# A change to a kernel

A Trainium2 kernel in raw Bass. Each change is traced through the code before it is run; then its result is given, and at the end why.

## The inputs

From the reference program:

~~~python
kernel_name = 'mk_decoder_preln_d1_seqx_r4_b1fb13'
~~~

The reference program's inputs, by name, type and shape:

~~~text
x: float32 [16, 128, 512]
ctx_2048: float32 [16, 128, 512]
mask_BxS2_ik0: int32 [16, 128]
L0_attn_Wqkv: float32 [512, 1536]
L0_attn_bqkv: float32 [1536]
L0_attn_Wo: float32 [512, 512]
L0_attn_bo: float32 [512]
L0_xattn_Wq: float32 [512, 512]
L0_xattn_bq: float32 [512]
L0_xattn_Wk: float32 [512, 512]
L0_xattn_bk: float32 [512]
L0_xattn_Wv: float32 [512, 512]
L0_xattn_bv: float32 [512]
L0_xattn_Wo: float32 [512, 512]
L0_xattn_bo: float32 [512]
L0_xattn_ln_gamma: float32 [512]
L0_xattn_ln_beta: float32 [512]
L0_xattn_residual_scale: float32 []
L0_ffn_gate_weight: float32 [64, 512]
L0_ffn_Wg: float32 [64, 352, 512]
L0_ffn_Wu: float32 [64, 352, 512]
L0_ffn_Wd: float32 [64, 512, 352]
L0_ffn_Sg: float32 [704, 512]
L0_ffn_Su: float32 [704, 512]
L0_ffn_Sd: float32 [512, 704]
~~~

## The kernel

This version passes the check below. Parts that the changes do not touch are left out, as marked.

~~~python
import concourse.bass as bass
from concourse import mybir
import math
from contextlib import ExitStack
F32 = mybir.dt.float32
F32R = mybir.dt.float32r
BF16 = mybir.dt.bfloat16
F16 = mybir.dt.float16
I32 = mybir.dt.int32
U32 = mybir.dt.uint32
ALU = mybir.AluOpType
ACT = mybir.ActivationFunctionType
AX = mybir.AxisListType.X
P = 128
BATCH, SEQ, H = 16, 128, 512
# ... lines 16 to 19 left out
SCALE = float(HD) ** -0.5
LN_EPS = 1e-5
LANES = 2
E, TOPK, GROUPS, TOPG = 64, 6, 8, 3
GSIZE = E // GROUPS
CAP = 192
SLOTS = E * CAP
# ... lines 27 to 47 left out
        at = 0
# ... lines 49 to 56 left out
        self.eng, self.sem, self.n = eng, sem, 0
    def link(self, ins):
        self.n += 1
        ins.then_inc(self.sem, 1)
        self.eng.wait_ge(self.sem, self.n)
# ... lines 62 to 72 left out
        one, two = self_extra(t)
# ... lines 74 to 87 left out
def self_phase(nc, x_in, pieces, bqkv, bo, out_x, stage, ident, kept, ctx_in, bk, bq, ahead_pieces, early):
    with ExitStack() as ctx:
        def sb(name, shape, dt=F32):
            return ctx.enter_context(nc.sbuf_tensor("s_" + name, shape, dt))
        def pb(name):
            return ctx.enter_context(nc.psum_tensor("s_" + name, [P, 512], F32))
        sems = []
        def sem(name):
            sems.append(nc.alloc_semaphore("s_" + name))
            return sems[-1]
# ... lines 98 to 288 left out
        def _(pool):
# ... lines 290 to 295 left out
            def constants():
# ... lines 297 to 300 left out
                chain.link(pool.tensor_scalar(bias_qk[:, 0:KC], bias_qk[:, 0:KC], SCALE, None, ALU.mult))
                pool.memset(mark[:], 0.0).then_inc(s_const, 1)
            def inv_std(t):
                pool.wait_ge(s_var, t + 1)
                chain.link(pool.tensor_tensor(rstd[t % 2][:], mv[t % 2][:, 1:2], eps[:], ALU.add))
                pool.tensor_tensor(rstd[t % 2][:], rstd[t % 2][:], minus_half[:], ALU.pow).then_inc(s_rstd, 1)
            def residual(t):
# ... lines 308 to 310 left out
                pool.tensor_tensor(xb[t % 2][:], xr[t % 2][:], bias_out[:], ALU.add).then_inc(s_xb, 1)
# ... lines 312 to 323 left out
            def ctx_lo(m):
                pool.wait_ge(s_ch, m + 1)
                cols = slice(m % XQ * P, (m % XQ + 1) * P)
                pool.tensor_tensor(xT[0][1][:, :, cols], ctx_stage(m), xT[0][0][:, :, cols].bitcast(F32),
                                   ALU.subtract).then_inc(s_cl, 1)
            def cross_inv_std(m):
                pool.wait_ge(s_cvar, m + 1)
                chain.link(pool.tensor_tensor(cx_rstd[m % 2][:], cx_mv[m % 2][:, 1:2], eps[:], ALU.add))
# ... lines 332 to 341 left out
            for t in range(BATCH):
# ... lines 343 to 357 left out
                if t == 13:
                    pool.wait_ge(s_bk, 32)
                    pool.tensor_scalar(kept["bias_q"][:], kept["bias_q"][:], SCALE, None, ALU.mult).then_inc(s_bqs, 1)
# ... lines 361 to 511 left out
        def _(dve):
# ... lines 513 to 523 left out
            def normed(t):
# ... lines 525 to 527 left out
                dve.tensor_scalar(xn[t % 2][:], x_sb[t % XQ][:], mv[t % 2][:, 0:1], rstd[t % 2][:, 0:1], ALU.subtract,
                                  ALU.mult).then_inc(s_xn, 1)
            def x_lo(t):
                cols = slice(t % XQ * P, (t % XQ + 1) * P)
# ... lines 532 to 536 left out
            def mask(t, j):
# ... lines 538 to 542 left out
                dve.tensor_reduce(nmax[:, j, :], prb[:, j, :, :], AX, ALU.max, negate=True).then_inc(s_max, 1)
            def v_out(t):
# ... lines 545 to 548 left out
                dve.tensor_tensor(v_sb[t % 2][:], pj[bank_of(use)][:], bias_v[:], ALU.add).then_inc(s_pr[bank_of(use)], 1)
# ... lines 550 to 557 left out
            def cross_x_lo(m):
                hi, lo = xT[1]
                cols = slice(m * P, (m + 1) * P)
# ... lines 561 to 568 left out
            def row_sums(t):
                for j in range(HPC):
                    dve.wait_ge(s_exp, HPC * t + j + 1)
                    ins = dve.tensor_reduce(rsum[:, j, :], prb[:, j, :, :], AX, ALU.add)
# ... lines 573 to 576 left out
            def attn_out(t):
# ... lines 578 to 581 left out
                dve.tensor_tensor(attn[:], ex[0][:], rb[:], ALU.mult).then_inc(s_er[0], 1)
            def output(t):
# ... lines 584 to 588 left out
                dve.tensor_tensor(x1[t % 2][:], pj[bank_of(use)][:], xb[t % 2][:], ALU.add).then_inc(s_pr[bank_of(use)], 1)
# ... lines 590 to 645 left out
        def _(pe):
# ... lines 647 to 660 left out
            def project_qk(q, i):
                out = fill(("qk", q, i))
                hi, lo = xT[q % 2]
                cols = slice(i * P, (i + 1) * P)
# ... lines 665 to 668 left out
            def project_v(t):
                out = fill(("v", t))
                hi, lo = xT[t // XQ % 2]
                toks = slice(t % XQ * P, (t % XQ + 1) * P)
# ... lines 673 to 676 left out
            def unit(use):
# ... lines 678 to 689 left out
                cols = slice(i * P, (i + 1) * P)
# ... lines 691 to 708 left out
            def scores(t):
                q, toks = t // XQ, slice(t % XQ * P, (t % XQ + 1) * P)
# ... lines 711 to 715 left out
                for c in range(KC):
                    for j in range(HPC):
                        r = slice(j * HD, (j + 1) * HD)
# ... lines 719 to 793 left out
CROSS_GROUPS = ((0, 1), (1, 3), (3, 5), (5, 7), (7, 9), (9, 11), (11, 13), (13, 15), (15, 16))
PAIR = 2
MS = 704
FULL = MS // P
HALF = MS - FULL * P
SCN = FULL + 1
# ... lines 800 to 804 left out
COPIED = 4
# ... lines 806 to 827 left out
def group_steps(g):
    last = CROSS_GROUPS[g][1] - 1
# ... lines 830 to 848 left out
def cross_phase(nc, x_in, ctx_in, pieces, vecs, out_x, stage, kept, early, route, ident, shared):
    with ExitStack() as ctx:
        def sb(name, shape, dt=F32):
            return ctx.enter_context(nc.sbuf_tensor("c_" + name, shape, dt))
        def pb(name):
            return ctx.enter_context(nc.psum_tensor("c_" + name, [P, 512], F32))
        sems = []
        def sem(name):
            sems.append(nc.alloc_semaphore("c_" + name))
            return sems[-1]
# ... lines 859 to 862 left out
        NG = len(CROSS_GROUPS)
# ... lines 864 to 890 left out
        iota_cap = sb("iota_cap", [P, CAP], F16)
# ... lines 892 to 906 left out
        late_entry = kept["qkT"][0][:, 0:KC, :].rearrange("p k n -> p (k n)")[:, 0:(PAIR + 1) * TOPK * CAP // 2].bitcast(
            F16).rearrange("p (k s) -> p k s", s=CAP)
# ... lines 909 to 934 left out
        entry = sb("entry", [P, PAIR * TOPK, CAP], F16)
# ... lines 936 to 949 left out
        tidf = ring(sb, "tidf", 2, [P, PAIR, 8])
# ... lines 951 to 953 left out
        posk = ring(sb, "posk", 2, [P, PAIR * TOPK])
        posm = sb("posm", [P, PAIR * TOPK])
        lmax = sb("lmax", [E, PAIR])
        lpos = sb("lpos", [E, PAIR])
        lnew = sb("lnew", [E, 1])
        last_tok = sb("last_tok", [E, 1])
# ... lines 960 to 972 left out
        s_xt, s_xh, s_xl = sem("xnT_in_psum"), sem("xT_hi_ready"), sem("xT_lo_ready")
        s_ch, s_cl = sem("ctx_hi_ready"), sem("ctx_lo_ready")
        s_pj = sem("projection_in_psum")
        s_pr = ring(sem, "projection_read", 2)
        s_er = ring(sem, "exchange_read", 2)
        s_sc, s_exp, s_clip = sem("scores_in_psum"), sem("exp_ready"), sem("scores_bounded")
        s_sum, s_rinv, s_rb = sem("sums_in_psum"), sem("rinv_ready"), sem("rinv_in_psum")
        s_pv, s_ah, s_al = sem("pv_in_psum"), sem("attnT_hi_ready"), sem("attnT_lo_ready")
        s_xb = sem("residual_ready")
        s_var2, s_fac, s_x3 = sem("delta_var_ready"), sem("delta_factor_ready"), sem("x3_ready")
        s_var3, s_rstd3, s_xf = sem("x3_var_ready"), sem("x3_rstd_ready"), sem("xf_ready")
        s_st, s_stf = ring(sem, "x3_stored", 2), ring(sem, "xf_stored", 2)
        s_aw = sem("attn_ready")
        s_ft, s_fh, s_fl = sem("xfT_in_psum"), sem("xfT_hi_ready"), sem("xfT_lo_ready")
        s_lg, s_lm = sem("logits_in_psum"), sem("logit_max_ready")
        s_choice, s_pos, s_posr = sem("choice_ready"), sem("positions_in_psum"), sem("positions_read")
# ... lines 989 to 994 stand in the diff
        s_fhi, s_flo = sem("shared_weight_hi"), sem("shared_weight_lo")
        s_fp, s_fr = sem("shared_unit_in_psum"), sem("shared_unit_read")
        s_fg = sem("shared_gate_ready")
        s_fm, s_fst = sem("shared_hidden_ready"), sem("shared_hidden_stored")
        s_dve, s_pool = sem("dve_step"), sem("pool_step")
        def split_piece(n):
            t, k, _, m = pieces[n][1]
            hi, lo = (wo, gate)[t]
            return (hi[:, k, :], lo[:, k, :]), m
        def final_T(t):
            if t // QT != AHEAD:
                return fT[0][:], fT[1][:]
            cols = slice(t % QT * P, (t % QT + 1) * P)
            return fq[0][:, :, cols], fq[1][:, :, cols]
        def shared_weight(i):
            w = (fg, fu)[i % 2]
# ... lines 1011 to 1019 left out
        def group_of(t):
            return [g for g, (a, b) in enumerate(CROSS_GROUPS) if a <= t < b][0]
# ... lines 1022 to 1028 left out
        def _(sp):
# ... lines 1030 to 1048 left out
            def store_xf(t):
                sp.wait_ge(s_xf, t + 1)
                sp.dma_start(route["xf"][t * P:(t + 1) * P, :], xf[t % 2]).then_inc(s_stf[t % 2], 16)
# ... lines 1052 to 1061 left out
            sp.dma_start(imask[:], route["mask"]).then_inc(s_mask, 16)
# ... lines 1063 to 1075 left out
                    if t < BATCH:
                        load_xr(t)
                for m in cross_fresh(t):
                    if m + XR < BATCH:
                        load_x(m + XR)
                for m in cross_context(t):
                    if m >= 2 * XQ + 2:
                        load_ctx(m)
                if t >= 2:
                    store_xf(t - 2)
                if t == 11:
                    sp.wait_ge(s_pj, filled(("q", QUADS - 1, KC - 1)))
                    load_shared(range(0, FIRST_LOADS))
                if t == 12:
                    load_shared(range(FIRST_LOADS, INNER))
            for c in range(SCN):
                sp.wait_ge(s_fm, c + 1)
# ... lines 1093 to 1098 stand in the diff
        @block.gpsimd
        def _(pool):
            chain = Steps(pool, s_pool)
            lk = chain.link
            lk(pool.memset(minus_half[:], -0.5))
            lk(pool.memset(eps[:], LN_EPS))
            def inv_std(m):
                pool.wait_ge(s_var, m - XQ + 1)
                lk(pool.tensor_tensor(rstd[m % XR][:], mv[m % XR][:, 1:2], eps[:], ALU.add))
                lk(pool.tensor_tensor(rstd[m % XR][:], rstd[m % XR][:], minus_half[:], ALU.pow))
                pool.tensor_scalar(nmr[m % XR][:], mv[m % XR][:, 0:1], rstd[m % XR][:, 0:1], -1.0, ALU.mult,
                                   ALU.mult).then_inc(s_rstd, 1)
            def context_lo(m):
                cols = slice(m % XQ * P, (m % XQ + 1) * P)
                pool.wait_ge(s_ch, context_count(m))
                pool.wait_ge(s_pj, filled(("v", m - XQ)))
                pool.tensor_tensor(cT[1][:, :, cols], ctx_sb[m % 2].rearrange("p (k s) -> p k s", k=KC),
                                   cT[0][:, :, cols].bitcast(F32), ALU.subtract).then_inc(s_cl, 1)
            def residual(t):
                pool.wait_ge(s_xr[t % 2], 16 * (t // 2 + 1))
                pool.tensor_tensor(xb[t % 2], xb[t % 2], beta[:], ALU.add).then_inc(s_xb, 1)
# ... lines 1120 to 1125 left out
                pool.wait_ge(s_er[0], exchanged(0, ("xf", t)))
                hi, lo = final_T(t)
                pool.tensor_tensor(lo, final_raw.rearrange("p (k s) -> p k s", k=KC), hi.bitcast(F32),
                                   ALU.subtract).then_inc(s_fl, 1)
            def delta_factor(t):
                pool.wait_ge(s_var2, t + 1)
                lk(pool.tensor_tensor(fac[:], mv2[:, 1:2], eps_rs[:], ALU.add))
                pool.tensor_tensor(fac[:], fac[:], minus_half[:], ALU.pow).then_inc(s_fac, 1)
            def final_rstd(t):
                pool.wait_ge(s_var3, t + 1)
                if t:
                    pool.wait_ge(s_xf, t)
                lk(pool.tensor_tensor(rstd3[:], mv3[:, 1:2], eps[:], ALU.add))
                lk(pool.tensor_tensor(rstd3[:], rstd3[:], minus_half[:], ALU.pow))
                pool.tensor_scalar(nmr3[:], mv3[:, 0:1], rstd3[:, 0:1], -1.0, ALU.mult, ALU.mult).then_inc(s_rstd3, 1)
            def shared_lo(i):
# ... lines 1142 to 1147 stand in the diff
                    pool.wait_ge(s_pr[bank_of(use)], emptied(use))
                else:
                    pool.wait_ge(s_fr, min(2 * c + 2, INNER) - EARLY)
                if c < COPIED:
                    pool.wait_ge(s_fg, c + 1)
                if c == FULL:
                    pool.wait_ge(s_fm, c)
                rows = slice(0, P) if c < FULL else slice(HALF, P)
                pool.tensor_tensor(f_hid[c][rows, :], f_hid[c][rows, :], f_up[c][rows, :], ALU.mult).then_inc(s_fm, 1)
            def constants():
                lk(pool.memset(pick[:], 0.0))
                lk(pool.affine_select(out=pick[:], in_=pick[:], pattern=[[-1, KC], [1, HD]],
                                      compare_op=ALU.not_equal, fill=1.0 + PROB_EPS, base=0, channel_multiplier=0))
                lk(pool.memset(pick[:, 0, KC:HD], 1.0))
                lk(pool.memset(spread[:], 0.0))
                lk(pool.affine_select(out=spread[:], in_=spread[:], pattern=[[-1, KC], [-HD, HPC], [0, HD]],
                                      compare_op=ALU.not_equal, fill=1.0, base=0, channel_multiplier=1))
                pool.memset(mark[:], 0.0).then_inc(s_pick, 1)
                lk(pool.iota(iota8[:], pattern=[[1, GROUPS]], base=0, channel_multiplier=0,
                             allow_small_or_imprecise_dtypes=True))
                lk(pool.iota(iota64[:], pattern=[[1, E]], base=0, channel_multiplier=0,
                             allow_small_or_imprecise_dtypes=True))
                lk(pool.memset(all_ones[:], 1.0))
                lk(pool.affine_select(out=before_me[:], in_=all_ones[:], pattern=[[1, P]],
                                      compare_op=ALU.is_gt, fill=0.0, base=0, channel_multiplier=-1))
                lk(pool.iota(diag_pos[:], pattern=[[1, P]], base=1, channel_multiplier=0,
                             allow_small_or_imprecise_dtypes=True))
                lk(pool.affine_select(out=diag_pos[:], in_=diag_pos[:], pattern=[[1, P]],
                                      compare_op=ALU.is_equal, fill=0.0, base=0, channel_multiplier=-1))
                lk(pool.memset(chosen[:, PAIR, :], 0.0))
                lk(pool.memset(count[:], 0.0))
                lk(pool.memset(last_tok[:], 0.0))
                lk(pool.memset(route["table"][:], 0.0))
                lk(pool.iota(iota_cap[:], pattern=[[1, CAP]], base=0, channel_multiplier=0,
                             allow_small_or_imprecise_dtypes=True))
                lk(pool.iota(token[:], pattern=[[P, BATCH]], base=0, channel_multiplier=1,
                             allow_small_or_imprecise_dtypes=True))
                lk(pool.iota(minus_token[:], pattern=[[-P, BATCH]], base=0, channel_multiplier=-1,
                             allow_small_or_imprecise_dtypes=True))
                lk(pool.iota(tbase[:], pattern=[[P, BATCH]], base=-1, channel_multiplier=0,
                             allow_small_or_imprecise_dtypes=True))
                pool.wait_ge(s_vec, 16 * len(vecs[3:]))
                lk(pool.tensor_scalar(rs[:], rs[:], 0.0, RES_MAX, ALU.max, ALU.min))
                lk(pool.tensor_tensor(rs[:], rs[:], rs[:], ALU.mult))
# ... lines 1192 to 1201 left out
                units = SHARED_SPLITS.get(t - 1, ())
                for i in units[0:2]:
                    shared_lo(i)
                if t >= LAST:
                    final_lo(t - 2)
                for i in units[2:4]:
                    shared_lo(i)
                for m in cross_context(t):
                    context_lo(m)
                for m in cross_fresh(t + 1):
                    inv_std(m)
                if t >= 1:
                    delta_factor(t - 1)
            final_rstd(BATCH - 2)
            attn_lo(BATCH - 1)
            residual(BATCH - 1)
# ... lines 1218 to 1226 stand in the diff
                (hi, _), m = split_piece(n)
                if n < KC:
                    act.wait_ge(early["wo"], 16 * KC)
                else:
                    act.wait_ge(s_stage[n % STAGES], 16)
                act.activation(hi, stage[:, n % STAGES, 0:m], ACT.Copy).then_inc(s_hi, 1)
            def context_hi(m):
                cols = slice(m % XQ * P, (m % XQ + 1) * P)
                act.wait_ge(s_c[m % 2], 16 * ((m - 2 * XQ) // 2 + 1))
                act.wait_ge(s_pj, filled(("v", m - XQ)))
                act.activation(cT[0][:, :, cols], ctx_sb[m % 2].rearrange("p (k s) -> p k s", k=KC),
                               ACT.Copy).then_inc(s_ch, 1)
            def x_hi(m):
                cols = slice(m % XQ * P, (m % XQ + 1) * P)
                act.wait_ge(s_xt, m - XQ + 1)
                if m >= 2 * XQ:
# ... lines 1243 to 1282 left out
            def attn_hi(t):
                if t < 0:
                    act.wait_ge(s_bvb, 1)
# ... lines 1286 to 1300 left out
            def table_entries(g, i):
                a, b = CROSS_GROUPS[g]
                act.wait_ge(s_posk, g + 1)
                if g == NG - 2:
# ... lines 1305 to 1307 left out
                rows = late_entry if g == NG - 2 else entry
                for k in range(i * TOPK, (i + 1) * TOPK):
                    act.activation(rows[:, k, :], iota_cap[:], ACT.Abs, bias=posk[g % 2][:, k:k + 1], scale=-1.0).then_inc(s_far, 1)
# ... lines 1311 to 1322 left out
            def shared_out(i):
                if i < EARLY:
                    use = ("f", i)
                    act.wait_ge(s_pj, filled(use))
                    bank, read = pj[bank_of(use)], s_pr[bank_of(use)]
                else:
                    act.wait_ge(s_fp, i - EARLY + 1)
                    bank, read = shared_bank(i), s_fr
                c = i // 2
                if i == INNER - 1:
                    act.activation(f_hid[c][HALF:P, :], bank[0:HALF, :], ACT.Silu)
                    act.activation(f_up[c][HALF:P, :], bank[HALF:P, :], ACT.Copy).then_inc(read, 1)
                elif i % 2 == 0:
                    act.activation(f_hid[c], bank[:], ACT.Copy if c < COPIED else ACT.Silu).then_inc(read, 1)
                else:
                    act.activation(f_up[c], bank[:], ACT.Copy).then_inc(read, 1)
            def shared_gate(c):
                if 2 * c < EARLY:
                    use = ("f", 2 * c)
                    act.wait_ge(s_pr[bank_of(use)], emptied(use))
                else:
                    act.wait_ge(s_fr, 2 * c + 1 - EARLY)
                act.activation(f_hid[c], f_hid[c], ACT.Silu).then_inc(s_fg, 1)
            def route_exp(t):
                g = group_of(t)
                act.wait_ge(s_lm, t + 1)
                if g >= 2:
                    act.wait_ge(s_choice, g - 1)
# ... lines 1351 to 1359 stand in the diff
                units = cross_units(t)
                fresh = cross_fresh(t)
                late = [u for u in (cross_units(t - 1)[2:3] if t else []) if u[0] == "q" and u[2] == 0]
                if t == 1:
                    for n in range(KC, len(pieces)):
                        split_hi(n)
                if t >= 1:
                    rinv_out(t - 1)
                exps(t, 0)
                for u in late:
                    unit_out(u)
                if t >= 1:
                    attn_hi(t - 1)
                if t >= 2:
                    final_norm(t - 2)
                for i in EARLY_UNITS.get(t, ())[0:1]:
                    shared_out(i)
# ... lines 1377 to 1385 left out
                for i in EARLY_UNITS.get(t, ())[1:2]:
                    shared_out(i)
                for m in cross_context(t):
                    context_hi(m)
                for g in range(NG - 3):
                    for i in range(CROSS_GROUPS[g][1] - CROSS_GROUPS[g][0]):
# ... lines 1392 to 1403 left out
                    shared_hi(i)
            rinv_out(BATCH - 1)
            shared_out(4)
            attn_hi(BATCH - 1)
            final_norm(BATCH - 2)
            final_hi(BATCH - 2)
            table_entries(NG - 3, 0)
            route_exp(BATCH - 2)
            final_norm(BATCH - 1)
            shared_out(5)
            final_hi(BATCH - 1)
            shared_out(6)
            table_entries(NG - 3, 1)
            shared_out(7)
            route_exp(BATCH - 1)
            for c in range(COPIED):
# ... lines 1420 to 1427 stand in the diff
            chain = Steps(dve, s_dve)
            link = chain.link
            def step_aside():
                dve.memset(scratch[:], 0.0)
            def split_lo(n):
                (hi, lo), m = split_piece(n)
                dve.wait_ge(s_hi, n + 1)
                dve.tensor_tensor(lo, stage[:, n % STAGES, 0:m], hi.bitcast(F32), ALU.subtract).then_inc(s_lo, 1)
            def attn_lo(t):
                dve.wait_ge(s_ah, t + 2)
                dve.tensor_tensor(aT[1][:].rearrange("p c s -> p (c s)"), attn[:],
                                  aT[0][:].rearrange("p c s -> p (c s)").bitcast(F32), ALU.subtract).then_inc(s_al, 1)
            def small_constants():
                dve.wait_ge(s_mask, 16)
                link(dve.tensor_scalar(attend[:], imask[:], 0.5, None, ALU.is_gt))
                dve.tensor_scalar(not_bias[:], attend[:], 1.0, CLIP, ALU.subtract, ALU.mult).then_inc(s_att, 1)
            def delta_eps():
                dve.wait_ge(s_const, 1)
                link(dve.reciprocal(eps_rs[:], rs[:]))
                link(dve.tensor_scalar(eps_rs[:], eps_rs[:], LN_EPS, None, ALU.mult))
# ... lines 1448 to 1455 left out
            def x_lo(m):
                cols = slice(m % XQ * P, (m % XQ + 1) * P)
# ... lines 1458 to 1472 left out
            def attn_out(t):
# ... lines 1474 to 1476 left out
                dve.tensor_tensor(attn[:], ex[0][:], rb[:], ALU.mult).then_inc(s_er[0], 1)
            def values_bias():
# ... lines 1479 to 1481 left out
                dve.tensor_tensor(bias_out[:], pj[bank_of(use)][:], bias_out[:], ALU.add).then_inc(s_pr[bank_of(use)], 1)
                dve.wait_ge(s_pr[bank_of(use)], emptied(use))
            def output(t):
                use = ("o", t)
                dve.wait_ge(s_pj, filled(use))
                dve.tensor_tensor(dlt, pj[bank_of(use)][:], bias_out[:], ALU.add).then_inc(s_pr[bank_of(use)], 1)
# ... lines 1488 to 1491 left out
            def delta(t):
                dve.wait_ge(s_fac, t + 1)
                link(dve.scalar_tensor_tensor(dlt, dlt, mv2[:, 0:1], gamma[:], ALU.subtract, ALU.mult))
# ... lines 1495 to 1497 left out
                dve.scalar_tensor_tensor(x3[t % 2][:], dlt, fac[:, 0:1], xb[t % 2], ALU.mult, ALU.add).then_inc(s_x3, 1)
# ... lines 1499 to 1507 left out
            def route_max(t):
                dve.wait_ge(s_lg, t + 1)
                dve.tensor_reduce(lneg[:, t:t + 1], ex[0][:, 0:E], AX, ALU.max, negate=True).then_inc(s_lm, 1)
            def rank_experts(g):
                a, b = CROSS_GROUPS[g]
# ... lines 1513 to 1517 left out
                link(dve.tensor_tensor(pr, pr, lsum[:, a:b].unsqueeze(2).broadcast_to([P, n, E]), ALU.mult))
                link(dve.tensor_reduce(gmax[:, 0:n, :].rearrange("p t g -> p (t g)"), grouped, AX, ALU.max))
# ... lines 1520 to 1531 left out
                link(ins)
                for i in range(n):
                    ins = dve.tensor_reduce(gmask[:, i, :], gone[:, i, :, :].rearrange("p k g -> p g k"), AX, ALU.add)
                link(ins)
                link(dve.tensor_tensor(grouped, grouped, gmask[:, 0:n, :].rearrange("p t g -> p (t g)").unsqueeze(2)
                                       .broadcast_to([P, n * GROUPS, GSIZE]), ALU.mult))
            def choose_experts(g):
                a, b = CROSS_GROUPS[g]
                n = b - a
                pr = prob[g % 2]
                hot = onehot[g % 2]
                link(dve.memset(pause[:], 0.0))
                step_aside()
                for i in range(n):
                    ins = dve.max(top[:, i, :], pr[:, i, :])
                link(ins)
                step_aside()
# ... lines 1549 to 1554 stand in the diff
                if g >= 2:
                    dve.wait_ge(s_tab, g - 1)
                for i in range(n):
                    ins = dve.tensor_tensor(hot[:, i * TOPK * E:(i + 1) * TOPK * E].rearrange("p (k e) -> p k e", k=TOPK),
                                            iota64[:].unsqueeze(1).broadcast_to([P, TOPK, E]),
                                            tidf[g % 2][:, i, 0:TOPK].unsqueeze(2).broadcast_to([P, TOPK, E]), ALU.is_equal)
                link(ins)
                with nc.allow_low_precision(reason="zeros and a single one are summed"):
                    for i in range(n):
                        ins = dve.tensor_reduce(chosen[:, PAIR - n + i, :], onehot[g % 2][:, i * TOPK * E:(i + 1) * TOPK * E
                                                                                          ].rearrange("p (k e) -> p e k", k=TOPK),
                                                AX, ALU.add)
                    ins.then_inc(s_choice, 1)
            def place_tokens(g):
                a, b = CROSS_GROUPS[g]
                n = b - a
                m = slice(0, n * TOPK)
                dve.wait_ge(s_pos, g + 1)
                dve.tensor_reduce(lmax[:, 0:n], sc[0][0:E, 1, 0:n * P].rearrange("p (t s) -> p t s", s=P), AX, ALU.max)
                link(dve.tensor_tensor(posn[:, 0:n, :], sc[0][:, 0, 0:n * E].rearrange("p (t e) -> p t e", e=E),
                                       count[:].unsqueeze(1).broadcast_to([P, n, E]), ALU.add))
                dve.tensor_tensor(count[:], sc[0][:, 0, n * E:(n + 1) * E], count[:], ALU.add).then_inc(s_posr, 1)
                for i in range(n):
                    part = slice(i * TOPK * E, (i + 1) * TOPK * E)
                    ins = dve.tensor_tensor(counted[:, part].rearrange("p (k e) -> p k e", k=TOPK),
                                            onehot[g % 2][:, part].rearrange("p (k e) -> p k e", k=TOPK),
                                            posn[:, i, :].unsqueeze(1).broadcast_to([P, TOPK, E]), ALU.mult)
# ... lines 1582 to 1587 stand in the diff
                g = NG - 1
                dve.wait_ge(s_posk, g + 1)
                dve.wait_ge(s_pj, len(proj_use))
                for k in range(TOPK):
                    ins = dve.tensor_scalar(late_entry[:, PAIR * TOPK + k, :], iota_cap[:], posk[g % 2][:, k:k + 1],
                                            token[:, BATCH - 1:BATCH], ALU.is_equal, ALU.mult)
                ins.then_inc(s_late, 1)
            def keep_slots(g):
                a, b = CROSS_GROUPS[g]
                n = b - a
# ... lines 1598 to 1603 stand in the diff
                dve.scalar_tensor_tensor(posm[:, m].rearrange("p (t k) -> p t k", k=TOPK), tidf[g % 2][:, 0:n, 0:TOPK],
                                         float(CAP), posm[:, m].rearrange("p (t k) -> p t k", k=TOPK), ALU.mult, ALU.add)
                link(dve.tensor_reduce(lnew[:], lpos[:, 0:n], AX, ALU.max))
                dve.tensor_copy(route["slot"][:, cols], posm[:, m])
                dve.tensor_tensor(last_tok[:], last_tok[:], lnew[:], ALU.max)
            def enter_names(g):
                dve.wait_ge(s_tab, g + 1)
                dve.tensor_tensor(route["table"][:, 0:CAP], sc[1][0:E, 0, 0:CAP], route["table"][:, 0:CAP],
                                  ALU.add).then_inc(s_tabr, 1)
            norm_stats(XQ)
            small_constants()
            dve.wait_ge(s_bv, 16)
            dve.tensor_copy(attn[:].rearrange("p (c s) -> p c s", c=KC),
                            bias_v[:].unsqueeze(2).broadcast_to([P, KC, P])).then_inc(s_bvb, 1)
            for t in range(BATCH):
                fresh = cross_fresh(t)
                choosing, placing, entering = ([g for g in range(NG) if group_steps(g)[s] == t] for s in range(3))
# ... lines 1621 to 1626 left out
                if t == 0:
                    dve.wait_ge(s_bvb, 1)
# ... lines 1629 to 1661 left out
            one, two, three = range(NG - 3, NG)
# ... lines 1663 to 1674 left out
            rank_experts(three)
            choose_experts(three)
            keep_slots(two)
            place_tokens(three)
            last_entries()
            keep_slots(three)
            enter_names(three)
            dve.wait_ge(s_tabr, NG - 2)
            link(dve.tensor_copy(route["table"][:, CAP - 1:CAP], last_tok[:]))
            dve.tensor_copy(route["table"][:, CAP:CAP + P - REST], route["table"][:, 0:P - REST])
        @block.tensor
        def _(pe):
# ... lines 1687 to 1694 left out
            def unit(use):
                out = fill(use)
                if use[0] == "v":
                    t = use[1]
                    toks = slice(t % XQ * P, (t % XQ + 1) * P)
# ... lines 1700 to 1702 left out
                else:
# ... lines 1704 to 1710 left out
                    cols = slice(i * P, (i + 1) * P)
# ... lines 1712 to 1718 left out
            def scores(t):
                q, toks = t // XQ, slice(t % XQ * P, (t % XQ + 1) * P)
# ... lines 1721 to 1727 left out
                placed, entered = ([g for g in range(NG) if group_steps(g)[s] < t] for s in (1, 2))
# ... lines 1729 to 1732 left out
                for c in range(KC):
                    for j in range(HPC):
                        r = slice(j * HD, (j + 1) * HD)
# ... lines 1736 to 1805 left out
            def positions(t, g):
                a, b = CROSS_GROUPS[g]
                n = b - a
                pe.wait_ge(s_choice, g + 1)
                if t < BATCH:
                    pe.wait_ge(s_clip, 2 * t + 1)
                elif g:
                    pe.wait_ge(s_posr, g)
                out = sc[0][:, 1, :]
                for i in range(n):
                    pe.matmul(out[0:E, i * P:(i + 1) * P], chosen[:, PAIR - n + i, :], diag_pos[:], start=True, stop=True)
                out = sc[0][:, 0, :]
                pe.matmul(out[:, 0:(n + 1) * E], before_me[:], chosen[:, PAIR - n:PAIR + 1, :].rearrange("p t e -> p (t e)"),
                          start=True, stop=False)
                for i in range(n):
                    ins = pe.matmul(out[:, (i + 1) * E:(n + 1) * E].rearrange("p (t e) -> p t e", e=E), all_ones[:],
                                    chosen[:, PAIR - n + i, :].unsqueeze(1).broadcast_to([P, n - i, E]), start=False,
                                    stop=i == n - 1)
                ins.then_inc(s_pos, 1)
            def table_part(t, g):
                a, b = CROSS_GROUPS[g]
                out = sc[1][0:E, 0, 0:CAP]
                late = g >= NG - 2
                if g == NG - 1:
# ... lines 1830 to 1834 left out
                if g:
                    pe.wait_ge(s_tabr, min(g, NG - 3))
                hot = onehot[g % 2]
                for k in range((b - a) * TOPK):
                    row = late_entry[:, (g - NG + 2) * PAIR * TOPK + k, :] if late else entry[:, k, :]
                    ins = pe.matmul(out, hot[:, k * E:(k + 1) * E], row, start=k == 0 and not late,
                                    stop=k == (b - a) * TOPK - 1 and g not in (NG - 3, NG - 2))
                ins.then_inc(s_tab, 1)
            for t in range(BATCH):
# ... lines 1844 to 1852 left out
                for g in range(NG):
                    if group_steps(g)[1] == t:
                        positions(t, g)
# ... lines 1856 to 1859 left out
                for g in range(NG):
# ... lines 1861 to 1880 left out
                    pe.wait_ge(s_const, 1)
                sums(t)
                attend_v(t)
            one, two, three = range(NG - 3, NG)
            shared_unit(4)
            widen(BATCH - 1)
            positions(BATCH, one)
            table_part(BATCH, one - 1)
            turn_final(BATCH - 2)
            project_out(BATCH - 1)
            logits(BATCH - 2)
            shared_unit(5)
            shared_unit(6)
            turn_final(BATCH - 1)
            shared_unit(7)
            logits(BATCH - 1)
# ... lines 1897 to 1905 stand in the diff
REST = CAP - P
XP = ((1, 0, 0, 128), (2, 1, 0, 64), (3, 1, 64, 64), (3, 0, 0, 128))
XPN = len(XP)
COLS = LANES * CAP // P
SHARED_LOADS = 16 * (3 + FULL + 2)
class Pair:
    def __init__(self, n, odd, uses):
        self.n, self.odd, self.uses = n, odd, uses
    def next(self):
        return Pair(self.n + 1, 1 - self.odd, self.uses + self.odd)
    def last(self):
        return Pair(self.n - 1, 1 - self.odd, self.uses - 1 + self.odd)
def pair(n):
    return Pair(n, n % 2, n // 2)
def two_pairs(i):
    return Pair(2 * i + 1, 1, i), Pair(2 * i + 2, 0, i + 1)
# ... lines 1922 to 1925 left out
def expert_programs(nc, sems, wg_in, wu_in, wd_in, xf, table, y_out, ident, shared_in, shared_raw, shared_loaded, ahead):
    turns = E // 2
    mine = Programs()
    with ExitStack() as ctx:
        def sb(name, shape, dt=F32):
            return ctx.enter_context(nc.sbuf_tensor("e_" + name, shape, dt))
        def pb(name):
            return ctx.enter_context(nc.psum_tensor("e_" + name, [P, 512], F32))
        def sem(name):
            sems.append(nc.alloc_semaphore("e_" + name))
            return sems[-1]
        def two(make, name, *a):
            return [make(f"{name}{b}", *a) for b in range(2)]
        shared_raw[:] = [sb("shared_g", [P, KC, MS + HALF]), sb("shared_u", [P, KC, FULL * P]), sb("shared_d", [P, SCN, H])]
# ... lines 1940 to 1948 left out
        h_raw = [two(sb, f"h_raw{p}_", [P, 3, CAP]) for p in range(2)]
        raw_d.append(two(sb, "raw_d1_", [P, 3, H]))
        names = sb("names", [P, E * CAP // P], U32)
# ... lines 1952 to 1958 left out
        low = two(sb, "low", [P, 2, CAP])
        total = sb("total", [P, 3, 2, CAP])
# ... lines 1961 to 1996 left out
        def sync(sp):
# ... lines 1998 to 2011 left out
            def store_main(g, b):
                e = 2 * g.n + b
                sp.wait_ge(s_ym, e + 1)
                sp.dma_start(y_out[bass.ds(e * CAP, P), :], y_main[b][:]).then_inc(s_stm[b], 16)
            def store_rest(g):
                sp.wait_ge(s_yr, g.n + 1)
                for b in range(2):
                    sp.dma_start(y_out[bass.ds((2 * g.n + b) * CAP + P, REST), :], y_rest[b * REST:(b + 1) * REST, :]
# ... lines 2020 to 2054 left out
        def gpsimd(pool):
            def gather(g, part):
# ... lines 2057 to 2062 left out
                if not isinstance(n, int):
                    pool.tensor_tensor(carry[:], xones[:], xones[:], ALU.mult)
# ... lines 2065 to 2101 left out
        def scalar(act):
# ... lines 2103 to 2109 left out
            def d_hi(g, b, part):
# ... lines 2111 to 2115 left out
                rows, cs = ((P, slice(0, 2)), (96, slice(2, 3)))[part]
# ... lines 2117 to 2121 left out
            def low_part(g, b, c):
                n, m = MCH[c][1], (b + c) % 2
                act.wait_ge(s_gu, 3 * (2 * g.n + b) + c + 1)
                act.activation(low[m][0:n], gu[m][0:n, :, CAP:2 * CAP], ACT.Copy).then_inc(s_low, 1)
# ... lines 2126 to 2186 left out
        def vector(dve):
# ... lines 2188 to 2195 left out
            def sums(g, b, c):
                n, m = MCH[c][1], (b + c) % 2
                dve.wait_ge(s_low, 3 * (2 * g.n + b) + c + 1)
                dve.tensor_tensor(total[0:n, c], gu[m][0:n, :, 0:CAP], low[m][0:n], ALU.add).then_inc(s_sum, 1)
            def hidden(g, b, c):
# ... lines 2201 to 2203 left out
                dve.tensor_tensor(h, total[0:n, c, 1, :], h, ALU.mult).then_inc(s_mul, 1)
# ... lines 2205 to 2262 left out
        def tensor(pe):
# ... lines 2264 to 2271 left out
            def gate_up(g, b):
# ... lines 2273 to 2275 left out
                toks = slice(b * CAP, (b + 1) * CAP)
                for c, (m, n) in enumerate(MCH):
                    if not (isinstance(g.n, int) and 3 * e + c < 2):
                        pe.wait_ge(s_sum, 3 * e + c - 1)
                    for w, bank in ((wg, gu[(b + c) % 2][:, 0]), (wu, gu[(b + c) % 2][:, 1])):
                        for k in range(KC):
                            pe.matmul(bank[0:n, 0:2 * CAP], w[b][0][:, k, m:m + n], xT[:, :, k, toks], start=k == 0,
                                      stop=False)
                            ins = pe.matmul(bank[0:n, 0:CAP], w[b][1][:, k, m:m + n], xT[:, 0, k, toks], start=False,
# ... lines 2285 to 2297 left out
            def down_rest(g):
# ... lines 2299 to 2303 left out
                for c, (_, n) in enumerate(MCH):
                    for b in range(2):
                        ins = pe.matmul(dn_rest[b * REST:(b + 1) * REST, :], h_raw[g.odd][b][0:n, c, P:CAP],
# ... lines 2307 to 2336 left out
def shared_buffers(nc, ctx):
    def sb(name, shape, dt=F32):
        return ctx.enter_context(nc.sbuf_tensor("h_" + name, shape, dt))
# ... lines 2340 to 2342 left out
def shared_programs(nc, sems, mine, own, raw, loaded, xf, x3, y_in, out, weight, slot, ident, experts, ahead_hidden):
# ... lines 2344 to 2346 left out
    with ExitStack() as ctx:
        def sb(name, shape, dt=F32):
            return ctx.enter_context(nc.sbuf_tensor("h_" + name, shape, dt))
        def pb(name):
            return ctx.enter_context(nc.psum_tensor("h_" + name, [P, 512], F32))
        def unused(n):
            ctx.enter_context(nc.sbuf_tensor(f"h_unused{n}_{len(sems)}", [P, n // 4], F32))
        def sem(name):
            sems.append(nc.alloc_semaphore("h_" + name))
            return sems[-1]
# ... lines 2357 to 2359 left out
        for half in (1, 0):
            sg[half] = sb(f"sg_{half}", [P, KC, MS + HALF], F32R)
            su[half] = sb(f"su_{half}", [P, KC, FULL * P], F32R)
            sd[half] = sb(f"sd_{half}", [P, SCN, H], F32R)
# ... lines 2364 to 2376 left out
        raw_hid = sb("raw_hidden", [P, SCN, QT * P])
# ... lines 2378 to 2399 left out
        for c in range(SCN):
            for src, w in ((raw_g, sg), (raw_u, su))[0:2 if c < FULL else 1]:
                m = slice(c * P, (c + 1) * P)
# ... lines 2403 to 2405 left out
        low_rows, high_rows = slice(0, HALF), slice(HALF, P)
# ... lines 2407 to 2413 left out
    def load_xf(sp, p):
        rows = slice(order[p] * QT * P, (order[p] + 1) * QT * P)
# ... lines 2416 to 2418 left out
    def sync(sp):
# ... lines 2420 to 2431 left out
        for p in range(turns):
# ... lines 2433 to 2435 left out
            if p == 0:
                for stored in free["y_stored"]:
                    sp.wait_ge(*stored)
                for c in range(SCN):
                    rows = slice(0, P) if c < FULL else slice(HALF, P)
# ... lines 2441 to 2448 left out
    def gpsimd(pool):
        pool.memset(ones[:], 1.0).then_inc(s_ones, 1)
        pool.wait_ge(s_ones, 1)
        def gather(n):
# ... lines 2453 to 2455 left out
            pool.tensor_copy(idx[b][:], slot[:, tile(n) * TOPK:(tile(n) + 1) * TOPK]).then_inc(s_idx[b], 1)
# ... lines 2457 to 2478 left out
    def scalar(act):
        def hidden_hi(p, c):
# ... lines 2481 to 2483 left out
            else:
                act.wait_ge(s_mul, SCN * p + c + 1)
# ... lines 2486 to 2490 left out
        def turn(p):
            for c in range(SCN):
                if c in (3, 4) and p + 2 < turns:
                    x_hi(act, p + 1, 2 * (c - 3), 2 * (c - 2))
                act.wait_ge(s_gu, SCN * p + c + 1)
# ... lines 2496 to 2506 left out
        act.wait_ge(s_rh, 16 * SCN)
        for c in range(SCN):
# ... lines 2509 to 2514 left out
    def x_lo(dve, p, t0, t1):
        for t in range(t0, t1):
            cols = slice(t * P, (t + 1) * P)
# ... lines 2518 to 2521 left out
    def vector(dve):
        def routed(n, ks=range(TOPK)):
# ... lines 2524 to 2529 left out
            for k in ks:
                dve.wait_ge(s_yk[b][k], 16 * (n // 2 + 1))
                dve.scalar_tensor_tensor(to[:], yk[b][:, k * H:(k + 1) * H], w_t[b][:, k:k + 1], to[:],
                                         ALU.mult, ALU.add).then_inc(s_acc[b], 1)
                dve.wait_ge(s_acc[b], TOPK * (n // 2) + k + 1)
        def finish(n):
# ... lines 2536 to 2539 left out
            dve.tensor_tensor(o_sb[b][:], dn[b][:], acc[n % AHEAD_SUMS][:], ALU.add).then_inc(s_o[b], 1)
        def hidden_lo(p, c):
            late = p == turns - 1
            src = raw_hid[:, c, :] if late else h_raw[c % 2][:]
            dve.wait_ge(s_hh, SCN * p + c + 1)
# ... lines 2545 to 2550 left out
        def chunks(p, between):
            for c in range(SCN):
                if c in (3, 4) and p + 2 < turns:
                    x_lo(dve, p + 1, 2 * (c - 3), 2 * (c - 2))
                dve.wait_ge(s_silu, SCN * p + c + 1)
                if SCN * p + c >= 2:
                    dve.wait_ge(s_hl, SCN * p + c - 1)
                bank, rows = (up[c % 2], slice(0, P)) if c < FULL else (gt[c % 2], high_rows)
                dve.tensor_tensor(h_raw[c % 2][rows, :], bank[rows, :], act_g[c % 2][rows, :], ALU.mult).then_inc(s_mul, 1)
# ... lines 2560 to 2586 left out
        for c in range(SCN):
# ... lines 2588 to 2604 left out
    def tensor(pe):
        def hidden(p):
# ... lines 2607 to 2609 left out
            for c in range(SCN):
                if p == 0:
                    pe.wait_ge(s_wl, min(2 * c + 2, INNER))
                if SCN * p + c >= 2:
                    pe.wait_ge(s_mul, SCN * p + c - 1)
                for w, bank in ((sg, gt[c % 2]), (su, up[c % 2]))[0:2 if c < FULL else 1]:
                    for k in range(KC):
                        m = slice(c * P, (c + 1) * P)
# ... lines 2618 to 2622 left out
        def down(p):
            late = p == turns - 1
            for t in range(QT):
# ... lines 2626 to 2630 left out
                toks, bank = slice(t * P, (t + 1) * P), dn[t % 2]
                for c in range(FULL):
                    if t == 0:
                        pe.wait_ge(s_hl, SCN * p + c + 1)
                    matmul3(pe, bank[:], (hid[late][0][:, c, toks], hid[late][1][:, c, toks]),
                            (sd[0][:, c, :], sd[1][:, c, :]), c == 0, False)
                if t == 0:
                    pe.wait_ge(s_hl, SCN * (p + 1))
# ... lines 2639 to 2651 left out
def feed_forward(nc, wg_in, wu_in, wd_in, shared_in, xf, x3, table, y, out, weight, slot, ident, ahead_hidden):
    with ExitStack() as ctx:
# ... lines 2654 to 2660 left out
        shared_programs(nc, sems, shared, own, raw, loaded, xf, x3, y, out, weight, slot, ident, experts, ahead_hidden)
# ... lines 2662 to 2703 left out
def build(nc, a, out):
    with ExitStack() as ctx:
        ident = ctx.enter_context(nc.sbuf_tensor("ident", [P, P], F32))
        weight = ctx.enter_context(nc.sbuf_tensor("weight", [P, BATCH * TOPK], F32))
        slot = ctx.enter_context(nc.sbuf_tensor("slot", [P, BATCH * TOPK], U32))
# ... lines 2709 to 2711 left out
        table = ctx.enter_context(nc.sbuf_tensor("table", [E, CAP + P - REST], F32))
        ahead_hidden = nc.dram_tensor("hidden_dram", [SCN * P, QT * P], F32, kind="Internal").ap()
# ... lines 2714 to 2720 left out
        with ExitStack() as attention:
            def sb(name, shape, dt=F32):
                return attention.enter_context(nc.sbuf_tensor("a_" + name, shape, dt))
# ... lines 2724 to 2728 left out
            def hb(name, shape):
                return halves.enter_context(nc.sbuf_tensor("a_" + name, shape, F32R))
# ... lines 2731 to 2744 left out
            cross_phase(nc, x1, a['ctx_2048'], cross_pieces,
                        [a[n + k] for k in ('bq', 'bk', 'bv', 'bo', 'ln_gamma', 'ln_beta', 'residual_scale')], x3,
                        stage, kept, early, dict(mask=a['mask_BxS2_ik0'], xf=xf, table=table, weight=weight, slot=slot),
                        ident, shared)
        feed_forward(nc, a['L0_ffn_Wg'], a['L0_ffn_Wu'], a['L0_ffn_Wd'],
                     [a['L0_ffn_Sg'], a['L0_ffn_Su'], a['L0_ffn_Sd']], xf, x3, table, y, out, weight, slot, ident, ahead_hidden)
# ... lines 2751 to 2765 left out
~~~

## The check

Each version is built for the chip and then run in the instruction-level simulator with its race detector on. The run must end, and the outputs must be finite and agree with the reference within bounds. A version can fail by a data race, a semaphore race, a deadlock, NaN or inf, wrong values, a read of memory that it has not written, or a refusal by the build. The simulator fills memory that was never written with NaN and refuses most reads of bytes that still belong to an earlier tile. The race detector takes semaphore waits and drains, with what follows from them, as order. Queue order serves between TensorE's matmuls and transposes, except in the row-tile case below; on another engine it does not order a compute instruction's write after an earlier compute instruction's read, whatever the distance. It also counts as data races, when nothing orders them, two engines on one PSUM bank and 32-partition quadrant, reads included; two matmuls from different row tiles of one tiling mode into one bank and quadrant; and two Pool instructions in which different Q7 cores both read or both write the same 16 partitions, the cores being counted from each operand's start partition. A wait on an engine's compute instruction covers its earlier compute instructions. Most reads of SBUF or PSUM bytes last written under another tensor's name are refused, padding included.

## Change 1, to the kernel above

~~~diff
--- before.py
+++ after.py
@@ -989,6 +989,7 @@
         s_bo, s_bvb = sem("bias_out_ready"), sem("bias_v_spread")
         s_posk, s_entry = sem("slots_of_tokens_ready"), sem("table_entries_ready")
         s_late = sem("late_entries_ready")
+        s_kept = sem("late_slots_ready")
         s_far = sem("slot_distances_ready")
         s_tab, s_tabr = sem("table_part_in_psum"), sem("table_part_read")
         s_fw = ring(sem, "shared_weights_loaded", 2)
@@ -1093,6 +1094,7 @@
                 rows = slice(0, P) if c < FULL else slice(HALF, P)
                 sp.dma_start(shared["hidden"][c * P + rows.start:(c + 1) * P, :], f_hid[c][rows, :]).then_inc(s_fst, 16)
             sp.wait_ge(s_fst, 16 * SCN)
+            sp.wait_ge(s_kept, 3)
             for b in range(2):
                 sp.wait_ge(s_st[b], 16 * BATCH // 2)
                 sp.wait_ge(s_stf[b], 16 * BATCH // 2)
@@ -1142,6 +1144,19 @@
                 pool.wait_ge(s_fhi, i + 1)
                 hi, lo = shared_weight(i)
                 pool.tensor_tensor(lo, f_raw[i], hi.bitcast(F32), ALU.subtract).then_inc(s_flo, 1)
+            def late_slots(g):
+                a, b = CROSS_GROUPS[g]
+                n = b - a
+                m = slice(0, n * TOPK)
+                if g == NG - 1:
+                    pool.wait_ge(s_fm, SCN)
+                pool.wait_ge(s_posk, g + 1)
+                ids = tidf[g % 2][:, 0:n, 0:TOPK]
+                lk(pool.tensor_scalar(posm[:, m], posk[g % 2][:, m], float(CAP - 1), None, ALU.min))
+                lk(pool.tensor_scalar(ids, ids, float(CAP), None, ALU.mult))
+                lk(pool.tensor_tensor(posm[:, m].rearrange("p (t k) -> p t k", k=TOPK),
+                                      posm[:, m].rearrange("p (t k) -> p t k", k=TOPK), ids, ALU.add))
+                pool.tensor_copy(route["slot"][:, a * TOPK:b * TOPK], posm[:, m]).then_inc(s_kept, 1)
             def shared_hidden(c):
                 if 2 * c + 1 < EARLY:
                     use = ("f", 2 * c + 1)
@@ -1218,9 +1233,14 @@
             final_lo(BATCH - 2)
             delta_factor(BATCH - 1)
             final_rstd(BATCH - 1)
+            late_slots(NG - 3)
             final_lo(BATCH - 1)
-            for c in range(SCN):
+            for c in range(COPIED):
                 shared_hidden(c)
+            late_slots(NG - 2)
+            for c in range(COPIED, SCN):
+                shared_hidden(c)
+            late_slots(NG - 1)
         @block.scalar
         def _(act):
             def split_hi(n):
@@ -1351,9 +1371,9 @@
                 act.activation(prob[g % 2][:, t - CROSS_GROUPS[g][0], :], ex[0][:, 0:E], ACT.Exp, bias=lneg[:, t:t + 1],
                                accum_out=lsum[:, t:t + 1]).then_inc(s_er[0], 1)
             normed(XQ)
-            act.wait_ge(s_bvb, 1)
             for n in range(KC):
                 split_hi(n)
+            act.wait_ge(s_bvb, 1)
             attn_hi(-1)
             act.wait_ge(s_att, 1)
             for t in range(BATCH):
@@ -1420,8 +1440,8 @@
                 shared_gate(c)
             table_entries(NG - 2, 0)
             shared_out(8)
+            shared_out(9)
             table_entries(NG - 2, 1)
-            shared_out(9)
             shared_out(10)
         @block.vector
         def _(dve):
@@ -1549,6 +1569,8 @@
                 for i in range(n):
                     ins = dve.max_index(tidx[:, i, :], top[:, i, :], pr[:, i, :])
                 link(ins)
+                if g == NG - 1:
+                    dve.wait_ge(s_kept, 1)
                 link(dve.tensor_copy(tidf[g % 2][:, 0:n, :], tidx[:, 0:n, :]))
                 dve.tensor_copy(route["weight"][:, a * TOPK:b * TOPK].rearrange("p (t k) -> p t k", k=TOPK),
                                 top[:, 0:n, 0:TOPK])
@@ -1582,6 +1604,8 @@
                 link(ins)
                 if g >= 2:
                     dve.wait_ge(s_entry, g - 1)
+                if g == NG - 1:
+                    dve.wait_ge(s_kept, 1)
                 dve.tensor_reduce(posk[g % 2][:, m], counted[:, 0:n * TOPK * E].rearrange("p (a e) -> p a e", e=E), AX,
                                   ALU.add).then_inc(s_posk, 1)
             def last_entries():
@@ -1598,6 +1622,11 @@
                 cols = slice(a * TOPK, b * TOPK)
                 m = slice(0, n * TOPK)
                 link(dve.tensor_tensor(lpos[:, 0:n], lmax[:, 0:n], tbase[:, a:b], ALU.add))
+                if g >= NG - 3:
+                    link(dve.scalar_tensor_tensor(lpos[:, 0:n], lmax[:, 0:n], 0.0, lpos[:, 0:n], ALU.is_gt, ALU.mult))
+                    link(dve.tensor_reduce(lnew[:], lpos[:, 0:n], AX, ALU.max))
+                    dve.tensor_tensor(last_tok[:], last_tok[:], lnew[:], ALU.max)
+                    return
                 dve.wait_ge(s_posk, g + 1)
                 dve.tensor_scalar(posm[:, m], posk[g % 2][:, m], float(CAP - 1), None, ALU.min)
                 link(dve.scalar_tensor_tensor(lpos[:, 0:n], lmax[:, 0:n], 0.0, lpos[:, 0:n], ALU.is_gt, ALU.mult))
@@ -1897,9 +1926,9 @@
             positions(BATCH, two)
             table_part(BATCH, one)
             shared_unit(8)
-            positions(BATCH, three)
             shared_unit(9)
             shared_unit(10)
+            positions(BATCH, three)
             table_part(BATCH, two)
             table_part(BATCH, three)
 M, MCH = 352, ((0, 128), (128, 128), (256, 96))
~~~

### Trace

1. Hunks in order.
 - New semaphore `s_kept`.
 - SP waits `s_kept` >= 3 before the phase's end.
 - A new Pool routine `late_slots(g)` touches `posm`, `posk`, `tidf` and `route["slot"]`.
 - Pool's tail places `late_slots` for groups 6, 7 and 8 around `final_lo(15)` and the `shared_hidden` calls.
 - ACT's `wait_ge(s_bvb, 1)` moves behind the `split_hi` calls.
 - ACT's `shared_out(9)` moves ahead of `table_entries(7, 1)`.
 - DVE waits `s_kept` >= 1 before writing `tidf` and `posk` of group 8.
 - `keep_slots` for g >= 6 computes only `last_tok` and returns.
 - PE's `positions(three)` moves behind `shared_unit(10)`.

2. Numbers. NG = 9; groups 6, 7, 8 are (11,13), (13,15), (15,16), so n = 2, 2, 1. Ring slots g % 2 are 0, 1, 0. FULL = 5, HALF = 64, SCN = 6, COPIED = 4, and `FULL` chunks give INNER = 11. Pool's tail is: `late_slots(6)`, `final_lo(15)`, hidden 0..3, `late_slots(7)`, hidden 4 and 5, `late_slots(8)`.

3. Arithmetic and operands of `late_slots`. It forms min(posk, 191), scales the ids by 192, adds, and copies to U32. The old DVE line was tidf * CAP + posm with the same clamp, so the integers are equal. Columns `a * TOPK:b * TOPK` are 66:78, 78:90 and 90:96, as before. All operands are SBUF, starting at partition 0, so the Pool may take them. Each of the three dependent steps goes through `lk`, which increments and waits, so every read after write inside the routine is ordered.

4. Is anyone still reading `tidf` when Pool scales it in place? For groups 6 to 8 its other printed reader is the `hot` build in `choose_experts(g)`, earlier on DVE than `place_tokens(g)`, whose last instruction raises `s_posk`. Pool waits `s_posk` >= g + 1, which covers it. The next writer of `tidf[0]` is `choose_experts(8)`, now behind `dve.wait_ge(s_kept, 1)`, which covers `late_slots(6)`. `tidf[1]` has no writer after group 7.

5. Does `posk[0]` survive until Pool has read it? The overwrite is `place_tokens(8)`, behind `s_kept` >= 1 and `s_entry` >= 7. Afterwards `last_entries` and `late_slots(8)` both only read. `posk[1]` is not rewritten after group 7.

6. Can Pool write `posm` while DVE still uses it for group 5? `keep_slots(5)` ends with a plain copy from `posm`. It must precede `place_tokens(6)`, since that rewrites the single `lmax` that `keep_slots(5)` reads; the exact lines are left out. With that order `s_posk` >= 7 covers the copy.

7. Write after read on `posm` within Pool: `late_slots(6)` ends in an unlinked `tensor_copy` reading `posm`, and `late_slots(7)` starts by overwriting it. Queue order does not count here. One path for the order runs through `s_posk` >= 8. `place_tokens(7)` waits `s_pos` >= 8 from `positions(BATCH, two)`, queued on PE after `logits(BATCH - 1)`. `final_lo(15)` raises `s_fl` after the copy, and the logits consume that low half; their wait on it is in left-out lines, but the operand is produced only there. That wait covers the earlier Pool copy, and the chain runs Pool, PE, DVE, Pool.

8. The same question for `late_slots(8)` after `late_slots(7)`. Its `pool.wait_ge(s_fm, SCN)` is met only by hidden 5, which follows the copy of group 7, so the copy is finished.

9. Q7 core placement: hidden 5 starts at partition 64, so its cores map differently from the routine's. Before it stands `pool.wait_ge(s_fm, c)` with c = 5, raised by hidden 4, which is behind `late_slots(7)`. After it stands the `s_fm` >= 6 wait. The Trainium skill's GPSIMD page says that consecutive Pool instructions are no barrier between cores; both sides have semaphore waits here, and the data is disjoint too.

10. Deadlock at `late_slots(6)`: it precedes `final_lo(15)`, so `s_posk` = 7 must not need `final_lo(15)`. ACT's `table_entries(NG - 3, 0)` already waits `s_posk` >= 7 and stands before `final_norm(15)` and `final_hi(15)`, whose output `final_lo(15)` reads. So `place_tokens(6)` was already reached before that point. `final_rstd(15)`, which `final_norm(15)` needs, is issued ahead of the new routine.

11. Deadlock at `late_slots(7)`: it holds back hidden 4 and 5 only. Their outputs go to SP's stores and to `s_fm`. `s_posk` = 8 needs `positions(two)`, which stands before `shared_unit(8)` on PE and needs no `s_fm`. Hidden 0..3 need `shared_gate(0..3)`, placed on ACT before `table_entries(7, 0)`. `late_slots(8)` needs `s_posk` = 9, then SP gets its third `s_kept`. `choose_experts(8)` waits for only the first, supplied by step 10.

12. PE and ACT moves. PE now runs units 8, 9, 10, then `positions(three)`, then the table parts. ACT runs entries (7,0), out 8, out 9, entries (7,1), out 10. `shared_out(9)` needs unit 9, which no longer waits for `s_choice` 9. If unit 10 needs its bank emptied by out 8 or out 9, both precede entries (7,1). `table_part(two)` needs entries (7,1), issued behind out 9 and not behind out 10. No ring forms.

13. Did unit 9 or 10 borrow an order from `positions(three)`'s waits? `shared_bank` and the waits of `shared_unit` are left out. `sc[0]` cannot plausibly be their bank, because the old order put unit 9 directly after `positions(three)` wrote it. A bank in `ex[0]` would need `route_exp(15)` finished; out 8 already stands after that on ACT. This stays a residual doubt.

14. The `s_bvb` move: `split_hi` reads `stage` behind `early["wo"]` and writes the weight halves; it touches neither `attn` nor `bias_v`. `attn_hi(-1)`, which does, still follows the wait. DVE raises `s_bvb` without needing `s_hi`, so waiting later cannot lock.

15. `keep_slots` for late groups: `lpos` add, gating and `lnew` reduce are all linked, then `last_tok` is updated. The removed `s_posk` wait also covered `lmax`, but linked steps in `place_tokens` follow the `lmax` reduce and cover it. For group 7, the next `lnew` write in group 8 lies behind several links. The final `last_tok` copy waits `s_tabr` >= 7, raised by `enter_names(three)` after the last update. The result value is unchanged.

16. Semaphores and the end: `s_kept` has one incrementing engine in queue order, and every wait is monotone. SP waits for 3 before the phase ends, so group 8's slots have landed before the feed-forward reads `slot`. All new names reuse buffers written under the same tensor.

17. Weighing: no fault was found in printed lines. The riskiest new access is the `posm` overwrite in `late_slots(7)`, closed by `pool.wait_ge(s_posk, g + 1)` through `s_pos` and `s_fl`. The remaining doubt is the unseen bank waits of units 9 and 10. The forecast is that the version passes.

Verdict before the run: it passes the check (chance of passing: 83 in 100).

### Result

The version passed the check. It also gave the right result on a Trainium2 chip.

## Why change 1 passed

A near version failed with a data race:

~~~text
RaceCondition: Serialization hazard (Pool instruction with Q7 core 0 reading SBUF partitions 64-79 then Pool instruction with Q7 core 4 reading SBUF partitions 64-79): the earlier instruction is Pool instruction #319 and engine Pool is only synchronized with Pool instructions through #318 when the current instruction issues; two Q7 cores both reading, or both writing, the same 16 SBUF partitions at the same time can corrupt data and hang the Pool engine (seen on trn2 hardware). Make the Pool engine wait for the earlier instruction's completion before it issues the current one.
Earlier instruction:
[cut]
~~~

From that version to this one:

~~~diff
--- before.py
+++ after.py
@@ -1149,4 +1149,6 @@
                 n = b - a
                 m = slice(0, n * TOPK)
+                if g == NG - 1:
+                    pool.wait_ge(s_fm, SCN)
                 pool.wait_ge(s_posk, g + 1)
                 ids = tidf[g % 2][:, 0:n, 0:TOPK]
~~~

The change most easily breaks at `late_slots(NG - 1)`, which follows `shared_hidden(5)` on Pool. For `c == FULL` the operands are `rows = slice(HALF, P)`, partitions 64 to 127. The Q7 cores are counted from the operand's start, so core 0 reads 64-79. The first instruction of `late_slots` reads `posk` from partition 0, where core 4 reads 64-79.

That matches the message's pair: core 0, then core 4, on "SBUF partitions 64-79", with Pool synchronized "only ... through #318". The likely pair is `shared_hidden(5)` as #319 and the first `tensor_scalar` of `late_slots(8)`; the message names no code lines.

The versions differ only by `if g == NG - 1:` and `pool.wait_ge(s_fm, SCN)`. SCN is 6, and the sixth `s_fm` increment comes from `shared_hidden(5)`, so the wait makes Pool await that completion. Without it, `pool.wait_ge(s_posk, g + 1)` gives no such order. The rule is the message's own; the GPSIMD page adds that consecutive Pool instructions are no barrier between cores.

On the other side, hidden 5 is behind `pool.wait_ge(s_fm, c)` with c = 5. In the kernel before the change, `shared_hidden(5)` was Pool's last instruction of the phase, so nothing followed it there.

The trace in hindsight. Steps 8 and 9 decide it: step 9 saw the differing core mapping at partition 64 and closed it with the `s_fm` >= 6 wait, the very line the near version lacks.

Steps 6 and 11 are false, both harmlessly. Step 6 says that `keep_slots(5)` "ends with a plain copy from `posm`"; the printed routine ends with the `last_tok` maximum, and the copy stands just before it, which leaves the order argued there unchanged. Step 11 says `late_slots(7)` "holds back hidden 4 and 5 only"; `late_slots(8)` follows on the same queue and is held back too. Its deadlock finding stands.

Steps 6, 7 and 13 rested partly on left-out lines, and step 13 on a guess about `sc[0]`. The pass settles those orders for the simulator's detector. Step 17 ranked the `posm` overwrite as the riskiest access; the near run shows the core overlap before `late_slots(8)` was the tighter place.

To carry over. When a full-partition Pool instruction is added after one whose operands start at partition 64, check that Pool waits for that instruction's completion, even if the two touch different buffers.
